# Graph convolution, layer norm and top-2 mixture-of-experts feed-forward

A Trainium2 kernel in raw Bass, and a series of changes to it. Each change is traced through the code, then its result is given.

The kernel handles 64 tiles of 128 rows in 16 quads, gathered into five routing groups of 8, 16, 16, 16 and 8 tiles. For each quad the vector and scalar engines normalise, the tensor engine transposes, convolves with ADJ and scores eight experts, and for each group the vector engine turns the top two scores into row indices. GpSimd scatters the normalised rows, split into high and low half-precision parts, to a DRAM buffer; 84 pairs of 128-row blocks then pass through the expert matmuls, and the results go back through YB and yrows to a gather and a weighted sum into X. The sync queue loads inputs and row chunks through the four-slot ring XB and stores the output, while the scalar queue stores YB, a three-slot ring. Every order between queues comes from counted semaphores.

## The inputs

The reference program's inputs, by name, type and shape:

~~~text
x: float32 [128, 64, 128]
adj: float32 [128, 64, 64]
L0_gnn_W_rel: float32 [128, 128]
L0_gnn_b_rel: float32 [128]
L0_gnn_W_root: float32 [128, 128]
L0_gnn_ln_gamma: float32 [128]
L0_gnn_ln_beta: float32 [128]
L0_ffn_Wg: float32 [8, 128]
L0_ffn_bg: float32 [8]
L0_ffn_W1: float32 [8, 512, 128]
L0_ffn_b1: float32 [8, 512]
L0_ffn_W2: float32 [8, 128, 512]
L0_ffn_b2: float32 [8, 128]
~~~

## The kernel

This version passes the check below. Parts that the changes do not touch are left out, as marked.

~~~python
import concourse.bass as bass
import concourse.mybir as mybir
from contextlib import ExitStack
F32 = mybir.dt.float32
F16 = mybir.dt.float16
I32 = mybir.dt.int32
ACT = mybir.ActivationFunctionType
ALU = mybir.AluOpType
AXX = mybir.AxisListType.X
P = 128
E = 8
HID = 512
C = HID // P
TILES = 64
GT = 4
GW = GT * P
NQ = TILES // GT
GS = (8, 16, 16, 16, 8)
G = len(GS)
T0 = [sum(GS[:g]) for g in range(G + 1)]
Q0 = [t // GT for t in T0]
NS = [2 * s + E for s in GS]
S0 = [sum(NS[:g]) for g in range(G + 1)]
P0 = [s // 2 for s in S0]
NP = P0[G]
NC = NP // 2
TM, NSM = max(GS), max(NS)
BW = 2 * P
CW = 2 * BW
XR, YR = 4, 3
EPS = 1e-5
XS = 4.0
W1S = 32.0
W2S = 64.0
HS = XS * W1S
YS = HS * W2S
NEG = -3.0e38
K_ID, K_ONE, K_M, K_E, K_BREL, K_BG, K_DESC, K_FIRST, K_GAM, K_BET, K_END = (
    0, 128, 256, 384, 512, 640, 648, 656, 656 + NSM, 657 + NSM, 658 + NSM)
H_ID, H_NEG1, H_NEG2, H_TRI, H_ONE, H_B2M, H_END = 0, 128, 256, 384, 512, 640, 768
START = {6: 2, 7: 5, 8: 8, 9: 11, 10: 15, 11: 19, 12: 23, 13: 27, 14: 32, 15: 37}
STATS = {2: 0, 3: 9, 4: 27}
ROUTE = {1: 0, 2: 17, 3: 33, 4: 43}
COMBINE = {0: 24, 1: 26, 2: 60, 3: 62, 4: 64, 5: 66, 6: 78, 7: 80, 8: 82, 9: 83}
def turns(n, j, ring):
    return len(range(j, n, ring))
def group_of(n, starts):
    return max(g for g in range(G) if starts[g] <= n)
def build(nc, x, adj, wgn, w1, w2, b1, b2, kf, kh, out):
    ctx = ExitStack()
    with ctx:
        def sb(name, shape, dt=F32):
            return ctx.enter_context(nc.sbuf_tensor(name, shape, dt))
        def pb(name, dt=F32):
            return ctx.enter_context(nc.psum_tensor(name, [P, 512], dt))
        def sem(name):
            return ctx.enter_context(nc.semaphore(name))
        rows = [nc.dram_tensor(f"rows{b}", [P * NSM, P], F32, kind="Internal").ap() for b in range(2)]
        yrows = [nc.dram_tensor(f"yrows{g}", [P * NS[g], P], F32, kind="Internal").ap() for g in range(G)]
        rows_p = [rows[g % 2][0:P * NS[g], :].rearrange("(p b) d -> p (b d)", p=P) for g in range(G)]
        yrows_p = [r.rearrange("(p b) d -> p (b d)", p=P) for r in yrows]
        KF = sb("KF", [P, K_END])
        KH = sb("KH", [P, H_END], F16)
        WGN = sb("WGN", [P, 2 * P + E])
        WF = sb("WF", [P, 2 * P + E])
        AF = sb("AF", [P, P])
        X = sb("X", [P, TILES * P])
        ADJ = sb("ADJ", [P, 4 * GW])
        YG = [sb("YG0", [P, 2 * TM * P]), sb("YG1", [P, 2 * TM * P])]
# ... lines 70 to 72 left out
        W2L = sb("W2L", [P, E * HID], F16)
        B2 = sb("B2", [P, E * P], F16)
        N4 = sb("N4", [P, 4 * GW])
        T4 = sb("T4", [P, 4 * GW])
        U4 = sb("U4", [P, 4 * GW])
        SCI, SHI = sb("SCI", [P, 2 * TILES]), sb("SHI", [P, 2 * TILES])
        SC1 = sb("SC1", [P, TILES])
        SCO, SHO = sb("SCO", [P, TILES]), sb("SHO", [P, TILES])
        STI, STO = sb("STI", [P, TM * 6]), sb("STO", [P, 2 * GT * 6])
        MEANI, MDIFI, VARI = sb("MEANI", [P, TM]), sb("MDIFI", [P, TM]), sb("VARI", [P, TM])
        MEANO, MDIFO, VARO = sb("MEANO", [P, 2 * GT]), sb("MDIFO", [P, 2 * GT]), sb("VARO", [P, 2 * GT])
        RAI, RTI = sb("RAI", [P, 2 * TM]), sb("RTI", [P, 2 * TM])
        RAO, RTO = sb("RAO", [P, 2 * GT]), sb("RTO", [P, 2 * GT])
        XHL = sb("XHL", [P, 2 * TM * 2 * P], F16)
        LG = sb("LG", [P, TILES * E])
        LG2 = sb("LG2", [P, TM * E])
        M1, M2, KM = sb("M1", [P, TM]), sb("M2", [P, TM]), sb("KM", [P, TM])
        EQ = sb("EQ", [P, TM * E])
        OH = sb("OH", [P, 2 * TM * E])
        DM, EX, DEN = sb("DM", [P, TM]), sb("EX", [P, TM]), sb("DEN", [P, TM])
        PR = sb("PR", [P, 2 * TILES])
        MK = sb("MK", [P, E * TM], F16)
        TOT, SC, POS = sb("TOT", [P, E * TM]), sb("SC", [P, E * TM]), sb("POS", [P, E * TM])
        CNT = sb("CNT", [P, E])
        CNI, PADI = sb("CNI", [P, E], I32), sb("PADI", [P, E], I32)
        PADF, PEND, SHF = sb("PADF", [P, E]), sb("PEND", [P, E]), sb("SHF", [P, E])
        SLF = sb("SLF", [P, 2 * TM])
        SLI, SLA, SLB = sb("SLI", [P, 2 * TM], I32), sb("SLA", [P, 2 * TM], I32), sb("SLB", [P, 2 * TM], I32)
        IDX = sb("IDX", [P, 2 * TILES], I32)
        BEF = sb("BEF", [1, NSM * (E - 1)])
        BES = sb("BES", [1, NSM])
        BEI = sb("BEI", [1, S0[G]], I32)
        XB = sb("XB", [P, XR * CW])
        YB = sb("YB", [P, YR * CW])
        XT = sb("XT", [P, 2 * 2 * BW], F16)
        HH = sb("HH", [P, 2 * C * BW], F16)
        HL = sb("HL", [P, 2 * C * BW], F16)
        B1R = XHL[:, :].bitcast(F32)
        B2F, BT = HL[:, :].bitcast(F32), HH[:, 0:E * P]
        ZW = NSM * P // 4
        ZERO = XB[:, 0:ZW]
        PH = [pb("PH0"), pb("PH1")]
        PX = pb("PX")
        PC = pb("PC")
        PY = [pb("PY0"), pb("PY1")]
        PA, PB = pb("PA"), pb("PB")
        WB = PX, *PY
        def banks(n):
            if n >= Q0[2]:
                return PA, PB, PC
            a, b = ((PA, PB), PH, (PA, PB), PH, (PA, PB), PY)[n]
            return a, b, b
        kf_in, wgn_in, kh_in = sem("kf_in"), sem("wgn_in"), sem("kh_in")
        x_in = [sem(f"x_in{g}") for g in range(G)]
        adj_zero, adj_in = sem("adj_zero"), [sem(f"adj_in{k}") for k in range(4)]
        w1_in, w2_in, b1_in, b2_in = sem("w1_in"), sem("w2_in"), sem("b1_in"), sem("b2_in")
        zero_made, zero_out = sem("zero_made"), [sem("zero_out0"), sem("zero_out1")]
        fold_made, fold_done, wf_made = sem("fold_made"), sem("fold_done"), sem("wf_made")
        w_done, whi_made, w_rest, wlo_made = sem("w_done"), sem("whi_made"), sem("w_rest"), sem("wlo_made")
        b2_zero, bt_made, b2_made = sem("b2_zero"), sem("bt_made"), sem("b2_made")
        dve_step, ones_made = sem("dve_step"), sem("ones_made")
        stats_made, sum_made = sem("stats_made"), sem("sum_made")
        h0_made, h0T_done, hT_made = sem("h0_made"), sem("h0T_done"), sem("hT_made")
        u_done, u_made, conv_done, conv_read = sem("u_done"), sem("u_made"), sem("conv_done"), sem("conv_read")
        scale_made, xn_made, xhi_made, xlo_made = sem("scale_made"), sem("xn_made"), sem("xhi_made"), sem("xlo_made")
        xnT_done, xnT_made, score_done, score_made = sem("xnT_done"), sem("xnT_made"), sem("score_done"), sem("score_made")
        gap_made, ex_made, mask_made, rank_done = sem("gap_made"), sem("ex_made"), sem("mask_made"), sem("rank_done")
        rank_used, slots_made, experts_made = sem("rank_used"), sem("slots_made"), sem("experts_made")
        scattered = [sem(f"scattered{g}") for g in range(G)]
        xb_in = [sem(f"xb_in{j}") for j in range(XR)]
        xT_done, xT_made = sem("xT_done"), sem("xT_made")
        ha_done, hb_done = sem("ha_done"), sem("hb_done")
        hia_made, hib_made, loa_made, lob_made = sem("hia_made"), sem("hib_made"), sem("loa_made"), sem("lob_made")
        y_done, y_made = sem("y_done"), sem("y_made")
        y_out = [sem(f"y_out{j}") for j in range(YR)]
        gathered = [sem(f"gathered{n}") for n in range(NQ)]
        combined, out_done = sem("combined"), sem("out_done")
        block = ctx.enter_context(nc.Block())
        def quad(t, n):
            return t[:, n % 4 * GW:(n % 4 + 1) * GW]
        def tile(t, k):
            return t[:, k * P:(k + 1) * P]
        def hi_lo(n):
            g = group_of(n, Q0)
            t = g % 2 * TM + (n - Q0[g]) * GT
            v = XHL[:, t * 2 * P:(t + GT) * 2 * P].rearrange("p (t s d) -> p s t d", s=2, d=P)
            return v[:, 0], v[:, 1]
        def chunk_cols(ch):
            g = group_of(2 * ch, P0)
            at = (2 * ch - P0[g]) * BW
            return g, slice(at, at + CW)
        @block.sync
        def _(sp):
            def load_adj(n):
                d = quad(ADJ, n).rearrange("p (t c) -> p t c", c=P)
                s = adj[:, n * GT * 64:(n + 1) * GT * 64].rearrange("p (t c) -> p t c", c=64)
                sp.dma_start(d[0:64, :, 0:64], s[0:64]).then_inc(adj_in[n % 4], 16)
                sp.dma_start(d[64:P, :, 64:P], s[64:P]).then_inc(adj_in[n % 4], 16)
            def load_x(g):
                a, b = T0[g] * P, T0[g + 1] * P
                sp.dma_start(X[:, a:b], x[:, a:b]).then_inc(x_in[g], 16)
            def load_rows(ch):
                g, c = chunk_cols(ch)
                if 2 * ch == P0[g]:
                    sp.wait_ge(scattered[g], 2 * GS[g] * 16)
                if ch >= XR:
                    sp.wait_ge(xT_done, 2 * (ch - XR) + 2)
                sp.dma_start(XB[:, ch % XR * CW:(ch % XR + 1) * CW], rows_p[g][:, c]).then_inc(xb_in[ch % XR], 16)
            def store_out(n):
                sp.wait_ge(combined, n + 1)
                sp.dma_start(out[:, n * GW:(n + 1) * GW], X[:, n * GW:(n + 1) * GW]).then_inc(out_done, 16)
            load_x(0)
            sp.dma_start(KF[:, :], kf[:, :]).then_inc(kf_in, 16)
            sp.dma_start(WGN[:, :], wgn[:, :]).then_inc(wgn_in, 16)
            sp.wait_ge(adj_zero, 1)
            load_adj(0)
            load_adj(1)
            load_x(1)
            sp.dma_start(KH[:, :], kh[:, :]).then_inc(kh_in, 16)
            load_adj(2)
            load_adj(3)
            for n in (4, 5):
                sp.wait_ge(conv_done, n - 3)
                load_adj(n)
            for b in range(2):
                sp.wait_ge(zero_out[b], 16)
            for ch in range(NC):
                load_rows(ch)
                for n, at in START.items():
                    if ch == at // 2 + 2:
                        sp.wait_ge(conv_done, n - 3)
                        load_adj(n)
                for n, at in COMBINE.items():
                    if ch == at // 2 + 6:
                        store_out(n)
            for n in range(NQ):
                if n not in COMBINE or COMBINE[n] // 2 + 6 >= NC:
                    store_out(n)
            sp.wait_ge(out_done, NQ * 16)
        @block.gpsimd
        def _(pool):
            nc.gpsimd.memset(ADJ[:, :], 0.0).then_inc(adj_zero, 1)
            nc.gpsimd.memset(ZERO, 0.0).then_inc(zero_made, 1)
            nc.gpsimd.memset(B2[:, :], 0.0).then_inc(b2_zero, 1)
            def scatter(g):
                pool.wait_ge(slots_made, g + 1)
                pool.wait_ge(xlo_made, Q0[g + 1])
                pool.wait_ge(xhi_made, Q0[g + 1])
                pool.wait_ge(zero_out[g % 2], 16)
                if g >= 2:
                    for j in range(XR):
                        pool.wait_ge(xb_in[j], 16 * turns(P0[g - 1] // 2, j, XR))
                for t in range(GS[g]):
                    for k in range(2):
                        col = 2 * T0[g] + k * GS[g] + t
                        src = (g % 2 * TM + t) * 2 * P
                        nc.gpsimd.indirect_dma_start(
                            rows[g % 2], bass.IndirectOffsetOnAxis(ap=IDX[:, col:col + 1], axis=0),
                            XHL[:, src:src + 2 * P].bitcast(F32), None).then_inc(scattered[g], 16)
            def gather(g):
                for j in range(YR):
                    pool.wait_ge(y_out[j], 16 * turns(P0[g + 1] // 2, j, YR))
                if g >= 2:
                    pool.wait_ge(combined, Q0[g - 1])
                for t in range(GS[g]):
                    for k in range(2):
                        col = 2 * T0[g] + k * GS[g] + t
                        dst = (t * 2 + k) * P
                        nc.gpsimd.indirect_dma_start(
                            YG[g % 2][:, dst:dst + P], None, yrows[g],
                            bass.IndirectOffsetOnAxis(ap=IDX[:, col:col + 1], axis=0)).then_inc(gathered[Q0[g] + t // GT], 16)
            scatter(0)
            scatter(1)
            gather(0)
            scatter(2)
            scatter(3)
            gather(1)
            scatter(4)
            gather(2)
            gather(3)
            gather(4)
            for n in range(NQ):
                pool.wait_ge(gathered[n], 2 * GT * 16)
        @block.vector
        def _(dve):
            steps = [0]
            def step(ins):
                ins.then_inc(dve_step, 1)
                steps[0] += 1
            def settle():
                dve.wait_ge(dve_step, steps[0])
            def once(ins):
                step(ins)
                settle()
            def guess(a, r, t):
                once(nc.vector.tensor_scalar(t.bitcast(I32), a.bitcast(I32), 1, None, ALU.logical_shift_right))
                once(nc.vector.tensor_scalar(r.bitcast(I32), t.bitcast(I32), -1.0, float(0x5F3759DF), ALU.mult, ALU.add))
            def newton(a, r, t):
                once(nc.vector.tensor_tensor(t, r, r, ALU.mult))
                once(nc.vector.scalar_tensor_tensor(t, t, -0.5, a, ALU.mult, ALU.mult))
                once(nc.vector.scalar_tensor_tensor(r, t, 1.5, r, ALU.add, ALU.mult))
            def moments(st, mean2, mdif, var):
                half = st.rearrange("p (k s) -> p s k", s=6)
                nc.vector.tensor_tensor(mean2, half[:, 1], half[:, 4], ALU.add)
                nc.vector.tensor_tensor(var, half[:, 2], half[:, 5], ALU.add)
                once(nc.vector.tensor_tensor(mdif, half[:, 1], half[:, 4], ALU.subtract))
                once(nc.vector.tensor_tensor(mdif, mdif, mdif, ALU.mult))
                once(nc.vector.scalar_tensor_tensor(var, mdif, P / 4.0, var, ALU.mult, ALU.add))
            def stats_in(g, i):
                if i == 0:
                    dve.wait_ge(x_in[g], 16)
                for k in range(GT * i, GT * i + GT):
                    step(nc.vector.bn_stats(STI[:, 6 * k:6 * k + 6], tile(X, T0[g] + k)))
            def scales_in_first(g):
                n = GS[g]
                settle()
                moments(STI[:, 0:6 * n], MEANI[:, 0:n], MDIFI[:, 0:n], VARI[:, 0:n])
                nc.vector.tensor_scalar(RAI[:, 0:n], VARI[:, 0:n], 1.0 / P, EPS, ALU.mult, ALU.add)
                once(nc.vector.tensor_scalar(RAI[:, n:2 * n], VARI[:, 0:n], (1.0 + EPS) / P, EPS * EPS, ALU.mult, ALU.add))
                a, r, t = RAI[:, 0:2 * n], SCI[:, 2 * T0[g]:2 * T0[g] + 2 * n], RTI[:, 0:2 * n]
                guess(a, r, t)
                newton(a, r, t)
            def scales_in_last(g):
                n, at = GS[g], 2 * T0[g]
                a, r, t = RAI[:, 0:2 * n], SCI[:, at:at + 2 * n], RTI[:, 0:2 * n]
                newton(a, r, t)
                newton(a, r, t)
                nc.vector.tensor_scalar(SC1[:, T0[g]:T0[g] + n], SCI[:, at:at + n], 1.0, None, ALU.add)
                for k in range(2):
                    ins = nc.vector.scalar_tensor_tensor(SHI[:, at + k * n:at + (k + 1) * n], MEANI[:, 0:n], -0.5,
                                                         SCI[:, at + k * n:at + (k + 1) * n], ALU.mult, ALU.mult)
                ins.then_inc(stats_made, 1)
                dve.wait_ge(stats_made, g + 1)
            def norm_in(n):
                g = group_of(n, Q0)
                if n >= 4:
                    dve.wait_ge(xnT_done, n - 3)
                    dve.wait_ge(xhi_made, n - 3)
                for k in range(GT):
                    t = n * GT + k
                    at = 2 * T0[g] + GS[g] + t - T0[g]
                    ins = nc.vector.tensor_scalar(quad(N4, n)[:, k * P:k * P + P - 1], X[:, t * P:t * P + P - 1],
                                                  SCI[:, at:at + 1], SHI[:, at:at + 1], ALU.mult, ALU.add)
                ins.then_inc(h0_made, 1)
            def residual(n):
                dve.wait_ge(conv_done, n + 1)
                dve.wait_ge(sum_made, n + 1)
                xv = X[:, n * GW:(n + 1) * GW]
                nc.vector.scalar_tensor_tensor(xv, banks(n)[0][:, :], 0.0, xv, ALU.max, ALU.add).then_inc(conv_read, 1)
                dve.wait_ge(conv_read, n + 1)
            def stats_out(n, i):
                for k in range(GT):
                    at = 6 * (GT * i + k)
                    step(nc.vector.bn_stats(STO[:, at:at + 6], tile(X, n * GT + k)))
            def scales_out_first(n, m):
                k = GT * m
                settle()
                moments(STO[:, 0:6 * k], MEANO[:, 0:k], MDIFO[:, 0:k], VARO[:, 0:k])
                once(nc.vector.tensor_scalar(RAO[:, 0:k], VARO[:, 0:k], 1.0 / P, EPS, ALU.mult, ALU.add))
                a, r, t = RAO[:, 0:k], SCO[:, n * GT:n * GT + k], RTO[:, 0:k]
                guess(a, r, t)
                newton(a, r, t)
            def scales_out_last(n, m):
                k = GT * m
                a, r, t = RAO[:, 0:k], SCO[:, n * GT:n * GT + k], RTO[:, 0:k]
                newton(a, r, t)
                newton(a, r, t)
                nc.vector.scalar_tensor_tensor(SHO[:, n * GT:n * GT + k], MEANO[:, 0:k], -0.5, r,
                                               ALU.mult, ALU.mult).then_inc(scale_made, m)
            def norm_out(n):
                dve.wait_ge(scale_made, n + 1)
                for k in range(GT):
                    t = n * GT + k
                    ins = nc.vector.tensor_scalar(quad(N4, n)[:, k * P:k * P + P - 1], X[:, t * P:t * P + P - 1],
                                                  SCO[:, t:t + 1], SHO[:, t:t + 1], ALU.mult, ALU.add)
                ins.then_inc(xn_made, 1)
            def split_low(n):
                dve.wait_ge(xhi_made, n + 1)
                hi, lo = hi_lo(n)
                nc.vector.scalar_tensor_tensor(lo, quad(N4, n).rearrange("p (t d) -> p t d", d=P), XS, hi,
                                               ALU.mult, ALU.subtract).then_inc(xlo_made, 1)
            def scores(n):
                dve.wait_ge(score_done, n + 1)
                src = banks(n)[0] if n < Q0[2] else PC
                nc.vector.tensor_copy(LG[:, n * GT * E:(n + 1) * GT * E], src[:, 0:GT * E]).then_inc(score_made, 1)
            def te(ap):
                return ap.rearrange("p (t e) -> p t e", e=E)
            def one_hot(m, src, top, oh):
                desc = KF[:, K_DESC:K_DESC + E].unsqueeze(1).to_broadcast([P, m, E])
                eq, km = te(EQ[:, 0:m * E]), KM[:, 0:m]
                once(nc.vector.tensor_reduce(top, te(src), AXX, ALU.max))
                once(nc.vector.tensor_tensor(eq, te(src), top.unsqueeze(2).to_broadcast([P, m, E]), ALU.is_equal))
                once(nc.vector.tensor_tensor(eq, eq, desc, ALU.mult))
                once(nc.vector.tensor_reduce(km, eq, AXX, ALU.max))
                once(nc.vector.tensor_tensor(te(oh), eq, km.unsqueeze(2).to_broadcast([P, m, E]), ALU.is_equal))
            def hots(m):
                return OH[:, 0:m * E], OH[:, TM * E:TM * E + m * E]
            def route_first(g):
                m = GS[g]
                dve.wait_ge(score_made, Q0[g + 1])
                one_hot(m, LG[:, T0[g] * E:T0[g + 1] * E], M1[:, 0:m], hots(m)[0])
            def route_second(g):
                m = GS[g]
                o1, o2 = hots(m)
                once(nc.vector.scalar_tensor_tensor(LG2[:, 0:m * E], o1, NEG, LG[:, T0[g] * E:T0[g + 1] * E], ALU.mult, ALU.add))
                one_hot(m, LG2[:, 0:m * E], M2[:, 0:m], o2)
                nc.vector.tensor_tensor(MK[:, 0:m * E].rearrange("p (e t) -> p t e", t=m), te(o1), te(o2),
                                        ALU.add).then_inc(mask_made, 1)
                nc.vector.tensor_tensor(DM[:, 0:m], M2[:, 0:m], M1[:, 0:m], ALU.subtract).then_inc(gap_made, 1)
            def route_slots(g):
                m = GS[g]
                tot, sc, pos = TOT[:, 0:m * E], SC[:, 0:m * E], POS[:, 0:m * E]
                def et(ap):
                    return ap.rearrange("p (e t) -> p e t", t=m)
                dve.wait_ge(rank_done, g + 1)
                once(nc.vector.tensor_copy(tot, PC[:, E * m:2 * E * m]))
# ... lines 389 to 398 left out
                once(nc.vector.tensor_tensor(SHF[:, :], SHF[:, :], et(sc)[:, :, m - 1], ALU.subtract))
                nc.vector.tensor_tensor(et(pos), et(pos), SHF[:, :].unsqueeze(2).to_broadcast([P, E, m]), ALU.add).then_inc(rank_used, 1)
                dve.wait_ge(rank_used, g + 1)
            def route_rows(g):
# ... lines 403 to 410 left out
                once(nc.vector.tensor_scalar(slb, sli, 7, None, ALU.logical_shift_right))
                nc.vector.scalar_tensor_tensor(IDX[:, 2 * T0[g]:2 * T0[g + 1]], sla, float(NS[g]), slb,
                                               ALU.mult, ALU.add).then_inc(slots_made, 1)
            def route_blocks(g):
                m, b = GS[g], NS[g]
                bef = BEF[:, 0:b * (E - 1)].rearrange("p (b e) -> p b e", e=E - 1)
                once(nc.vector.tensor_tensor(bef, KF[0:1, K_FIRST:K_FIRST + b].unsqueeze(2).to_broadcast([1, b, E - 1]),
                                             PEND[0:1, 0:E - 1].unsqueeze(1).to_broadcast([1, b, E - 1]), ALU.is_ge))
                once(nc.vector.tensor_reduce(BES[:, 0:b], bef, AXX, ALU.add))
                nc.vector.tensor_scalar(BEI[:, S0[g]:S0[g + 1]], BES[:, 0:b], float(P), None, ALU.mult).then_inc(experts_made, 1)
                p1 = PR[:, 2 * T0[g]:2 * T0[g] + m]
                dve.wait_ge(ex_made, g + 1)
                once(nc.vector.tensor_scalar(DEN[:, 0:m], EX[:, 0:m], 1.0, None, ALU.add))
                once(nc.vector.reciprocal(p1, DEN[:, 0:m]))
                once(nc.vector.tensor_tensor(PR[:, 2 * T0[g] + m:2 * T0[g] + 2 * m], EX[:, 0:m], p1, ALU.mult))
            def low_half(p, h):
                dve.wait_ge((hia_made, hib_made)[h], p + 1)
                at = (p % 2 * 2 + h) * 2 * BW
                nc.vector.scalar_tensor_tensor(HL[:, at:at + 2 * BW], PH[h][:, :], 0.0, HH[:, at:at + 2 * BW],
                                               ALU.max, ALU.subtract).then_inc((loa_made, lob_made)[h], 1)
            def combine(n):
                g = group_of(n, Q0)
                dve.wait_ge(gathered[n], 2 * GT * 16)
                for e in range(2):
                    for k in range(GT):
                        t = n * GT + k
                        y = tile(YG[g % 2], (t - T0[g]) * 2 + e)
                        pr = 2 * T0[g] + e * GS[g] + t - T0[g]
                        ins = nc.vector.scalar_tensor_tensor(tile(X, t), y, PR[:, pr:pr + 1], tile(X, t), ALU.mult, ALU.add)
                        if e == 0:
# ... lines 441 to 461 left out
            def pair_of_quads(n):
                for i in range(2):
                    residual(n + i)
                    stats_out(n + i, i)
                scales_out_first(n, 2)
                scales_out_last(n, 2)
                norm_out(n)
                norm_out(n + 1)
# ... lines 470 to 481 left out
            dve.wait_ge(bt_made, 1)
            nc.vector.scalar_tensor_tensor(B2[32:33, :], B2F[32:33, :], YS / 64.0, BT[32:33, :],
                                           ALU.mult, ALU.subtract).then_inc(b2_made, 1)
            pair_of_quads(2)
# ... lines 486 to 534 left out
        def _(act):
            def h0_make(n):
                g = group_of(n, Q0)
                act.wait_ge(stats_made, g + 1)
                act.wait_ge(xnT_done, n - 3)
                act.wait_ge(xlo_made, n - 3)
                for k in range(GT):
                    t = n * GT + k
                    at = 2 * T0[g] + GS[g] + t - T0[g]
                    ins = nc.scalar.activation(quad(N4, n)[:, k * P:k * P + P - 1], X[:, t * P:t * P + P - 1], ACT.Identity,
                                               bias=SHI[:, at:at + 1], scale=SCI[:, at:at + 1])
                ins.then_inc(h0_made, 1)
            def plus_norm(n):
                g = group_of(n, Q0)
                act.wait_ge(stats_made, g + 1)
                act.wait_ge(h0_made, n + 1)
                for k in range(GT):
                    t = n * GT + k
                    at = 2 * T0[g] + t - T0[g]
                    ins = nc.scalar.activation(tile(X, t), tile(X, t), ACT.Identity, bias=SHI[:, at:at + 1], scale=SC1[:, t:t + 1])
                ins.then_inc(sum_made, 1)
            def norm_out(n):
                act.wait_ge(scale_made, n + 1)
                for k in range(GT):
                    t = n * GT + k
                    ins = nc.scalar.activation(quad(N4, n)[:, k * P:k * P + P - 1], X[:, t * P:t * P + P - 1], ACT.Identity,
                                               bias=SHO[:, t:t + 1], scale=SCO[:, t:t + 1])
                ins.then_inc(xn_made, 1)
            def hT_copy(n):
                act.wait_ge(h0T_done, n + 1)
                if n >= 4:
                    act.wait_ge(score_done, n - 3)
                nc.scalar.copy(quad(T4, n), banks(n)[0][:, :]).then_inc(hT_made, 1)
            def u_copy(n):
                act.wait_ge(u_done, n + 1)
                nc.scalar.copy(quad(U4, n), banks(n)[1][:, :]).then_inc(u_made, 1)
            def split_high(n):
                act.wait_ge(xn_made, n + 1)
                g = group_of(n, Q0)
                if g >= 2:
                    act.wait_ge(scattered[g - 2], 2 * GS[g - 2] * 16)
                nc.scalar.activation(hi_lo(n)[0], quad(N4, n).rearrange("p (t d) -> p t d", d=P), ACT.Copy,
                                     scale=XS).then_inc(xhi_made, 1)
            def xnT_copy(n):
                act.wait_ge(xnT_done, n + 1)
                nc.scalar.copy(quad(T4, n), banks(n)[2][:, :]).then_inc(xnT_made, 1)
            def exp_gap(g):
                act.wait_ge(gap_made, g + 1)
                nc.scalar.activation(EX[:, 0:GS[g]], DM[:, 0:GS[g]], ACT.Exp).then_inc(ex_made, 1)
            def weight_high(c):
                act.wait_ge(w_done, c + 1)
                hi, s = (W1H, W1S) if c < E else (W2H, W2S)
                nc.scalar.mul(hi[:, c % E * HID:(c % E + 1) * HID], WB[c % 3][:, :], s).then_inc(whi_made, 1)
            def weight_low(c):
                act.wait_ge(w_rest, c + 1)
                lo, s = (W1L, W1S) if c < E else (W2L, W2S)
                nc.scalar.mul(lo[:, c % E * HID:(c % E + 1) * HID], WB[c % 3][:, :], s).then_inc(wlo_made, 1)
            def split_weights(first):
                for c in range(first, first + E):
                    weight_high(c)
                    if c > first:
                        weight_low(c - 1)
                weight_low(first + E - 1)
            def xT_copy(p):
                act.wait_ge(xT_done, p + 1)
                if p >= 2:
                    act.wait_ge(hb_done, p - 1)
                nc.scalar.copy(XT[:, p % 2 * 2 * BW:(p % 2 + 1) * 2 * BW], PX[:, 0:BW].bitcast(F16)).then_inc(xT_made, 1)
            def high_half(p, h):
                act.wait_ge((ha_done, hb_done)[h], p + 1)
                if p >= 2:
                    act.wait_ge(y_done, p - 1)
                at = (p % 2 * 2 + h) * 2 * BW
                nc.scalar.activation(HH[:, at:at + 2 * BW], PH[h][:, :], ACT.Relu).then_inc((hia_made, hib_made)[h], 1)
            def y_copy(p):
                ch = p // 2
                act.wait_ge(y_done, p + 1)
                if p % 2 == 0 and ch >= YR:
                    act.wait_ge(y_out[ch % YR], 16 * (ch // YR))
                at = ch % YR * CW + p % 2 * BW
                nc.scalar.mul(YB[:, at:at + BW], PY[p % 2][:, 0:BW], 1.0 / YS).then_inc(y_made, 1)
            def store_y(ch):
                g, c = chunk_cols(ch)
                act.wait_ge(y_made, 2 * ch + 2)
                act.dma_start(yrows_p[g][:, c], YB[:, ch % YR * CW:(ch % YR + 1) * CW]).then_inc(y_out[ch % YR], 16)
            act.wait_ge(x_in[0], 16)
            act.dma_start(B1R[0:1, :], b1[:, :]).then_inc(b1_in, 16)
            act.dma_start(YG[0][:, :], w1[:, :]).then_inc(w1_in, 16)
            act.dma_start(YG[1][:, :], w2[:, :]).then_inc(w2_in, 16)
            for r in (0, 32):
                act.dma_start(B2F[r:r + 1, :], b2[:, :]).then_inc(b2_in, 16)
            act.wait_ge(fold_done, 1)
            nc.scalar.copy(WF[:, :], PA[:, 0:2 * P + E]).then_inc(wf_made, 1)
            act.wait_ge(zero_made, 1)
            for b in range(2):
                act.dma_start(rows[b].rearrange("(p n b) d -> p n (b d)", p=P, n=4),
                              ZERO.unsqueeze(1).to_broadcast([P, 4, ZW])).then_inc(zero_out[b], 16)
            for g in (2, 3, 4):
                a, b = T0[g] * P, T0[g + 1] * P
                act.dma_start(X[:, a:b], x[:, a:b]).then_inc(x_in[g], 16)
            for n in (0, 1):
                hT_copy(n)
            for n in (0, 1):
                u_copy(n)
            for n in (0, 1):
                plus_norm(n)
            split_weights(0)
            for n in (0, 1):
                split_high(n)
            for n in (0, 1):
                xnT_copy(n)
            act.wait_ge(b2_zero, 1)
            act.wait_ge(b2_in, 32)
            nc.scalar.activation(B2[0:1, :], B2F[0:1, :], ACT.Copy, scale=YS / 64.0).then_inc(b2_made, 1)
            nc.scalar.activation(BT[32:33, :], B2F[32:33, :], ACT.Copy, scale=YS / 64.0).then_inc(bt_made, 1)
            exp_gap(0)
            for n in (2, 3):
                hT_copy(n)
            for n in (2, 3):
                u_copy(n)
            for n in (2, 3):
                plus_norm(n)
            split_weights(E)
# ... lines 658 to 680 left out
                for n, at in START.items():
                    if p == at + 5:
                        xnT_copy(n)
                    if p == at + 1:
                        u_copy(n)
                    if p == at:
                        h0_make(n)
                if p:
                    y_copy(p - 1)
                for n, at in START.items():
                    if p == at + 5:
                        split_high(n)
                    if p == at + 4:
                        norm_out(n)
                    if p == at + 1:
                        plus_norm(n)
                    if p == at:
                        hT_copy(n)
                for g, at in ROUTE.items():
                    if p == at + 2:
                        exp_gap(g)
            y_copy(NP - 1)
            store_y(NC - 1)
        @block.tensor
        def _(pe):
            ident, ident16 = KF[:, K_ID:K_ID + P], KH[:, H_ID:H_ID + P]
            def h0_transpose(n):
                pe.wait_ge(h0_made, n + 1)
                for k in range(GT):
                    last = nc.tensor.transpose(tile(banks(n)[0], k), tile(quad(N4, n), k), ident)
                last.then_inc(h0T_done, 1)
            def relation(n):
                pe.wait_ge(hT_made, n + 1)
                for k in range(GT):
                    last = nc.tensor.matmul(tile(banks(n)[1], k), tile(quad(T4, n), k), WF[:, 0:P], start=True, stop=True)
                last.then_inc(u_done, 1)
            def convolve(n):
                pe.wait_ge(u_made, n + 1)
                pe.wait_ge(adj_in[n % 4], 32 * (n // 4 + 1))
                for k in range(GT):
                    o = tile(banks(n)[0], k)
                    nc.tensor.matmul(o, tile(quad(T4, n), k), WF[:, P:2 * P], start=True, stop=False)
                    last = nc.tensor.matmul(o, tile(quad(ADJ, n), k), tile(quad(U4, n), k), start=False, stop=True)
                last.then_inc(conv_done, 1)
            def xn_transpose(n):
                pe.wait_ge(xn_made, n + 1)
                for k in range(GT):
                    last = nc.tensor.transpose(tile(banks(n)[2], k), tile(quad(N4, n), k), ident)
                last.then_inc(xnT_done, 1)
            def score(n):
                pe.wait_ge(xnT_made, n + 1)
                bank = banks(n)[0] if n < Q0[2] else PC
                if n < Q0[2]:
                    pe.wait_ge(conv_read, n + 1)
                for k in range(GT):
                    last = nc.tensor.matmul(bank[:, k * E:(k + 1) * E], tile(quad(T4, n), k), WF[:, 2 * P:2 * P + E], start=True, stop=True)
                last.then_inc(score_done, 1)
            def rank(g):
                m = GS[g] * E
                pe.wait_ge(mask_made, g + 1)
                nc.tensor.matmul(PC[:, 0:m], KH[:, H_TRI:H_TRI + P], MK[:, 0:m], start=True, stop=True)
                nc.tensor.matmul(PC[:, m:2 * m], KH[:, H_ONE:H_ONE + P], MK[:, 0:m], start=True, stop=True).then_inc(rank_done, 1)
            def weight_whole(c):
                if c >= 3:
                    pe.wait_ge(wlo_made, c - 2)
                w = slice(c % E * HID, (c % E + 1) * HID)
                if c < E:
                    nc.tensor.matmul(WB[c % 3][:, :], KF[:, K_M:K_M + P], YG[0][:, w], start=True, stop=False)
                    nc.tensor.matmul(WB[c % 3][:, :], KF[0:1, K_E:K_E + P], B1R[0:1, w], start=False, stop=True).then_inc(w_done, 1)
                else:
                    nc.tensor.matmul(WB[c % 3][:, :], ident, YG[1][:, w], start=True, stop=True).then_inc(w_done, 1)
            def weight_rest(c):
                pe.wait_ge(whi_made, c + 1)
                hi, neg = (W1H, H_NEG1) if c < E else (W2H, H_NEG2)
                nc.tensor.matmul(WB[c % 3][:, :], KH[:, neg:neg + P], hi[:, c % E * HID:(c % E + 1) * HID],
                                 start=False, stop=True, skip_group_check=True).then_inc(w_rest, 1)
            def split_weights(first):
                for c in range(first, first + E):
                    weight_whole(c)
                    if c > first:
                        weight_rest(c - 1)
                weight_rest(first + E - 1)
            def rows_transpose(p):
                ch = p // 2
                if p % 2 == 0:
                    pe.wait_ge(xb_in[ch % XR], 16 * (ch // XR + 1))
                if p:
                    pe.wait_ge(xT_made, p)
                px = PX[:, 0:BW].bitcast(F16)
                for t in range(2):
                    at = ch % XR * CW + p % 2 * BW + t * P
                    src = XB[:, at:at + P].bitcast(F16)
                    for s in range(2):
                        last = nc.tensor.transpose(px[:, s * BW + t * P:s * BW + (t + 1) * P], src[:, s * P:(s + 1) * P], ident16)
                last.then_inc(xT_done, 1)
            def expert(b):
                return pe.value_load(BEI[0:1, b:b + 1], min_val=0, max_val=(E - 1) * P)
            def hidden(p, es):
                pe.wait_ge(xT_made, p + 1)
# ... lines 780 to 793 left out
            def output(p, es):
# ... lines 795 to 798 left out
                for t in range(2):
                    py = PY[p % 2][:, t * P:(t + 1) * P]
                    nc.tensor.matmul(py, KH[:, H_B2M:H_B2M + P], B2[:, bass.ds(es[t], P)], start=True, stop=False)
                    for c in range(C):
                        at = (p % 2 * C + c) * BW + t * P
# ... lines 804 to 822 left out
            for n in (0, 1):
                convolve(n)
            pe.wait_ge(w1_in, 16)
            pe.wait_ge(b1_in, 16)
            pe.wait_ge(kh_in, 16)
            split_weights(0)
# ... lines 829 to 838 left out
            for n in (2, 3):
                convolve(n)
            pe.wait_ge(w2_in, 16)
            split_weights(E)
            for n in (2, 3):
# ... lines 844 to 862 left out
            for p in range(NP):
                if p in P0:
                    pe.wait_ge(experts_made, P0.index(p) + 1)
                if p + 1 < NP:
                    rows_transpose(p + 1)
                es = [expert(2 * p), expert(2 * p + 1)]
                hidden(p, es)
                for n, at in START.items():
                    if p == at + 5:
                        pe.wait_ge(score_made, n)
                        pe.wait_ge(rank_used, group_of(n, Q0))
                        xn_transpose(n)
                    if p == at + 1:
# ... lines 876 to 894 left out
def kernel(**inputs):
# ... lines 896 to 898 left out
    def c(a):
        return np.ascontiguousarray(a)
    a = {k: np.asarray(v) for k, v in inputs.items()}
    f32, f16 = np.float32, np.float16
# ... lines 903 to 921 left out
    arrays = {
        "x": c(a["x"].reshape(TILES, P, P).transpose(1, 0, 2).reshape(P, TILES * P)),
        "adj": c(a["adj"].reshape(TILES, 2, 64, 64).transpose(1, 3, 0, 2).reshape(P, TILES * 64)),
        "wgn": c(np.concatenate([a["L0_gnn_W_rel"], a["L0_gnn_W_root"], a["L0_ffn_Wg"].T], axis=1)),
        "w1": c(a["L0_ffn_W1"].transpose(2, 0, 1).reshape(P, E * HID)),
        "w2": c(a["L0_ffn_W2"].reshape(E, P, C, P).transpose(3, 0, 2, 1).reshape(P, E * HID)),
        "b1": c(a["L0_ffn_b1"].reshape(1, E * HID)),
        "b2": c(a["L0_ffn_b2"].reshape(1, E * P)),
        "kf": kf, "kh": kh,
    }
    nc = bacc.Bacc("TRN2", target_bir_lowering=False, num_devices=1)
    aps = {n: nc.dram_tensor("in_" + n, v.shape, mybir.dt.from_np(v.dtype), kind="ExternalInput").ap()
           for n, v in arrays.items()}
    out = nc.dram_tensor("out", (P, TILES * P), F32, kind="ExternalOutput").ap()
    build(nc, **aps, out=out)
    r = run_bass_kernel_spmd(nc, [{"in_" + n: v for n, v in arrays.items()}], core_ids=[0])
    res = r.results[0]["out"]
    return np.ascontiguousarray(res.reshape(P, TILES, P).transpose(1, 0, 2).reshape(a["x"].shape))
~~~

## The check

Each version is built for the chip and then run in the instruction-level simulator with its race detector on. The run must end, and the outputs must be finite and agree with the reference within bounds. A version can fail by a data race (a PSUM bank conflict among them), a semaphore race, a deadlock, NaN or inf, wrong values, a read of memory that it has not written, or a refusal by the build. The simulator fills memory that was never written with NaN and refuses most reads of bytes that still belong to an earlier tile.

## Change 1, to the kernel above

~~~diff
--- before.py
+++ after.py
@@ -181,19 +181,32 @@
             def store_out(n):
                 sp.wait_ge(combined, n + 1)
                 sp.dma_start(out[:, n * GW:(n + 1) * GW], X[:, n * GW:(n + 1) * GW]).then_inc(out_done, 16)
+            def zero_rows(b):
+                sp.wait_ge(zero_made, 1)
+                sp.dma_start(rows[b].rearrange("(p n b) d -> p n (b d)", p=P, n=4),
+                             ZERO.unsqueeze(1).to_broadcast([P, 4, ZW])).then_inc(zero_out[b], 16)
             load_x(0)
             sp.dma_start(KF[:, :], kf[:, :]).then_inc(kf_in, 16)
             sp.dma_start(WGN[:, :], wgn[:, :]).then_inc(wgn_in, 16)
             sp.wait_ge(adj_zero, 1)
             load_adj(0)
             load_adj(1)
+            sp.dma_start(B1R[0:1, :], b1[:, :]).then_inc(b1_in, 16)
             load_x(1)
             sp.dma_start(KH[:, :], kh[:, :]).then_inc(kh_in, 16)
+            sp.dma_start(YG[0][:, :], w1[:, :]).then_inc(w1_in, 16)
             load_adj(2)
             load_adj(3)
+            sp.dma_start(YG[1][:, :], w2[:, :]).then_inc(w2_in, 16)
+            for r in (0, 32):
+                sp.dma_start(B2F[r:r + 1, :], b2[:, :]).then_inc(b2_in, 16)
+            zero_rows(0)
             for n in (4, 5):
                 sp.wait_ge(conv_done, n - 3)
                 load_adj(n)
+            zero_rows(1)
+            for g in range(2, G):
+                load_x(g)
             for b in range(2):
                 sp.wait_ge(zero_out[b], 16)
             for ch in range(NC):
~~~

The change issues, on the sync queue, the loads of B1R, YG, B2F and X groups 2 to 4 and the zeroing of rows, leaving the scalar queue's transfers in place. Two things are to be checked: whether each wait on w1_in, w2_in, b1_in, b2_in, x_in and zero_out covers every transfer that increments it, and whether no transfer rewrites YG, X or rows while another access uses those bytes.

The scalar block keeps `act.dma_start(B1R[0:1, :], b1[:, :]).then_inc(b1_in, 16)`, and the sync block now issues the same transfer after `load_adj(1)`. So b1_in collects 32 while the tensor queue waits `pe.wait_ge(b1_in, 16)`. Likewise w1_in, w2_in, x_in[2] to x_in[4] and both zero_out collect 32 against waits of 16, and b2_in 64 against 32. The Trainium skill's page "DMA: Bandwidth & Descriptors" states that engine completions of two transfers on one semaphore can add up before either has landed. None of these waits covers both transfers.

B1R is a view of XHL, and both transfers write all 4096 floats of its partition 0. The scalar one waits only for x_in[0], raised by `load_x(0)`; the sync one follows `sp.wait_ge(adj_zero, 1)`. Neither waits for b1_in, and they sit on different queues.

The two writes of XHL are therefore unordered, and the later one can land on rows that split_high(0) has stored there. YG, B2F, X and rows are doubled too, but B1R is the first doubled transfer on either queue.

Verdict: it fails with a data race.

Result: the version failed with a data race.

~~~text
RaceCondition: Single-core race (core 0)
WRITE(XHL) without proper synchronization with prior op WRITE(XHL) that updates b1_in to 16, but this WRITE only waited on b1_in >= 0. Both are SDMA packets (numbered per (queue, engine) ring, over the whole run, in the order their producers registered them): prior is packets on HWDGE queue of Activation (qActDynamicHW) engines 0 (#0 on engine 0); current is packets on HWDGE queue of SP (qSPDynamicHW) engines 0 (#7 on engine 0): different DMA queues, and nothing but a waited semaphore orders packets across queues. Remedy: wait the earlier DMA's semaphore before issuing the later one.
[cut]
~~~

## Change 2, to the kernel above

~~~diff
--- before.py
+++ after.py
@@ -102,6 +102,7 @@
         BEF = sb("BEF", [1, NSM * (E - 1)])
         BES = sb("BES", [1, NSM])
         BEI = sb("BEI", [1, S0[G]], I32)
+        IDLE = sb("IDLE", [P, 1])
         XB = sb("XB", [P, XR * CW])
         YB = sb("YB", [P, YR * CW])
         XT = sb("XT", [P, 2 * 2 * BW], F16)
@@ -144,7 +145,7 @@
         ha_done, hb_done = sem("ha_done"), sem("hb_done")
         hia_made, hib_made, loa_made, lob_made = sem("hia_made"), sem("hib_made"), sem("loa_made"), sem("lob_made")
         y_done, y_made = sem("y_done"), sem("y_made")
-        y_out = [sem(f"y_out{j}") for j in range(YR)]
+        y_out = [sem(f"y_out{g}") for g in range(G)]
         gathered = [sem(f"gathered{n}") for n in range(NQ)]
         combined, out_done = sem("combined"), sem("out_done")
         block = ctx.enter_context(nc.Block())
@@ -181,19 +182,32 @@
             def store_out(n):
                 sp.wait_ge(combined, n + 1)
                 sp.dma_start(out[:, n * GW:(n + 1) * GW], X[:, n * GW:(n + 1) * GW]).then_inc(out_done, 16)
+            def zero_rows(b):
+                sp.wait_ge(zero_made, 1)
+                sp.dma_start(rows[b].rearrange("(p n b) d -> p n (b d)", p=P, n=4),
+                             ZERO.unsqueeze(1).to_broadcast([P, 4, ZW])).then_inc(zero_out[b], 16)
             load_x(0)
             sp.dma_start(KF[:, :], kf[:, :]).then_inc(kf_in, 16)
             sp.dma_start(WGN[:, :], wgn[:, :]).then_inc(wgn_in, 16)
             sp.wait_ge(adj_zero, 1)
             load_adj(0)
             load_adj(1)
+            sp.dma_start(B1R[0:1, :], b1[:, :]).then_inc(b1_in, 16)
             load_x(1)
             sp.dma_start(KH[:, :], kh[:, :]).then_inc(kh_in, 16)
+            sp.dma_start(YG[0][:, :], w1[:, :]).then_inc(w1_in, 16)
             load_adj(2)
             load_adj(3)
+            sp.dma_start(YG[1][:, :], w2[:, :]).then_inc(w2_in, 16)
+            for r in (0, 32):
+                sp.dma_start(B2F[r:r + 1, :], b2[:, :]).then_inc(b2_in, 16)
+            zero_rows(0)
             for n in (4, 5):
                 sp.wait_ge(conv_done, n - 3)
                 load_adj(n)
+            zero_rows(1)
+            for g in range(2, G):
+                load_x(g)
             for b in range(2):
                 sp.wait_ge(zero_out[b], 16)
             for ch in range(NC):
@@ -617,21 +631,10 @@
                 g, c = chunk_cols(ch)
                 act.wait_ge(y_made, 2 * ch + 2)
                 act.dma_start(yrows_p[g][:, c], YB[:, ch % YR * CW:(ch % YR + 1) * CW]).then_inc(y_out[ch % YR], 16)
-            act.wait_ge(x_in[0], 16)
-            act.dma_start(B1R[0:1, :], b1[:, :]).then_inc(b1_in, 16)
-            act.dma_start(YG[0][:, :], w1[:, :]).then_inc(w1_in, 16)
-            act.dma_start(YG[1][:, :], w2[:, :]).then_inc(w2_in, 16)
-            for r in (0, 32):
-                act.dma_start(B2F[r:r + 1, :], b2[:, :]).then_inc(b2_in, 16)
+            act.wait_ge(b2_zero, 1)
+            nc.scalar.activation(IDLE[:, :], B2[:, 0:1], ACT.Identity)
             act.wait_ge(fold_done, 1)
             nc.scalar.copy(WF[:, :], PA[:, 0:2 * P + E]).then_inc(wf_made, 1)
-            act.wait_ge(zero_made, 1)
-            for b in range(2):
-                act.dma_start(rows[b].rearrange("(p n b) d -> p n (b d)", p=P, n=4),
-                              ZERO.unsqueeze(1).to_broadcast([P, 4, ZW])).then_inc(zero_out[b], 16)
-            for g in (2, 3, 4):
-                a, b = T0[g] * P, T0[g + 1] * P
-                act.dma_start(X[:, a:b], x[:, a:b]).then_inc(x_in[g], 16)
             for n in (0, 1):
                 hT_copy(n)
             for n in (0, 1):
~~~

The change moves the early weight, bias, X and zeroing transfers from the scalar queue to the sync queue, adds an activation into IDLE, and gives y_out G entries. Two things are to be checked: whether the conv_done counts awaited before zero_rows(1) and load_x(g) can be reached without those transfers, and whether the activation's read of B2 is ordered against every write of those bytes.

Before its first wait on conv_done the sync queue issues X groups 0 and 1, KF, WGN, KH, four adj quads, B1R, both YG, B2F and `zero_rows(0)`, whose zero_made comes from a GpSimd memset that waits for nothing. The awaited counts are 1 and 2, raised by convolve(0) and convolve(1). Those need u_made 1 and 2 and 32 on adj_in[0] and adj_in[1], for tiles 0 to 7. They stand before `pe.wait_ge(w1_in, 16)`, and u_copy stands before `split_weights(0)`. X groups 2 to 4 begin at tile 24, and rows[1] is first used by scatter(1). Neither count needs the later transfers.

B2[:, 0:1] has three writers: the memset that raises b2_zero, the scalar write of B2[0:1, :], and the vector write of B2[32:33, :]. The read waits for b2_zero. The scalar write comes later on the scalar queue, which the Trainium skill's page "PSUM — Partial Sum Buffer" calls strict FIFO, and behind hT_copy(0)'s wait for h0T_done, which the tensor queue raises after its wait for wf_made, raised by a scalar copy that follows the read. The vector write waits for bt_made, raised later still on that queue.

All y_out uses index 0 to 2, so entries 3 and 4 stay idle.

Verdict: it passes the check.

Result: the version passed the check.

## Change 3, to the kernel above

~~~diff
--- before.py
+++ after.py
@@ -42,8 +42,6 @@
 STATS = {2: 0, 3: 9, 4: 27}
 ROUTE = {1: 0, 2: 17, 3: 33, 4: 43}
 COMBINE = {0: 24, 1: 26, 2: 60, 3: 62, 4: 64, 5: 66, 6: 78, 7: 80, 8: 82, 9: 83}
-def turns(n, j, ring):
-    return len(range(j, n, ring))
 def group_of(n, starts):
     return max(g for g in range(G) if starts[g] <= n)
 def build(nc, x, adj, wgn, w1, w2, b1, b2, kf, kh, out):
@@ -144,7 +142,7 @@
         ha_done, hb_done = sem("ha_done"), sem("hb_done")
         hia_made, hib_made, loa_made, lob_made = sem("hia_made"), sem("hib_made"), sem("loa_made"), sem("lob_made")
         y_done, y_made = sem("y_done"), sem("y_made")
-        y_out = [sem(f"y_out{j}") for j in range(YR)]
+        y_out = [sem(f"y_out{g}") for g in range(G)]
         gathered = [sem(f"gathered{n}") for n in range(NQ)]
         combined, out_done = sem("combined"), sem("out_done")
         block = ctx.enter_context(nc.Block())
@@ -221,7 +219,7 @@
                 pool.wait_ge(zero_out[g % 2], 16)
                 if g >= 2:
                     for j in range(XR):
-                        pool.wait_ge(xb_in[j], 16 * turns(P0[g - 1] // 2, j, XR))
+                        pool.wait_ge(xb_in[j], 16 * len([ch for ch in range(P0[g - 1] // 2) if ch % XR == j]))
                 for t in range(GS[g]):
                     for k in range(2):
                         col = 2 * T0[g] + k * GS[g] + t
@@ -230,8 +228,7 @@
                             rows[g % 2], bass.IndirectOffsetOnAxis(ap=IDX[:, col:col + 1], axis=0),
                             XHL[:, src:src + 2 * P].bitcast(F32), None).then_inc(scattered[g], 16)
             def gather(g):
-                for j in range(YR):
-                    pool.wait_ge(y_out[j], 16 * turns(P0[g + 1] // 2, j, YR))
+                pool.wait_ge(y_out[g], 16 * (NS[g] // 4))
                 if g >= 2:
                     pool.wait_ge(combined, Q0[g - 1])
                 for t in range(GS[g]):
@@ -610,13 +607,14 @@
                 ch = p // 2
                 act.wait_ge(y_done, p + 1)
                 if p % 2 == 0 and ch >= YR:
-                    act.wait_ge(y_out[ch % YR], 16 * (ch // YR))
+                    g = group_of(2 * (ch - YR), P0)
+                    act.wait_ge(y_out[g], 16 * (ch - YR - P0[g] // 2 + 1))
                 at = ch % YR * CW + p % 2 * BW
                 nc.scalar.mul(YB[:, at:at + BW], PY[p % 2][:, 0:BW], 1.0 / YS).then_inc(y_made, 1)
             def store_y(ch):
                 g, c = chunk_cols(ch)
                 act.wait_ge(y_made, 2 * ch + 2)
-                act.dma_start(yrows_p[g][:, c], YB[:, ch % YR * CW:(ch % YR + 1) * CW]).then_inc(y_out[ch % YR], 16)
+                act.dma_start(yrows_p[g][:, c], YB[:, ch % YR * CW:(ch % YR + 1) * CW]).then_inc(y_out[g], 16)
             act.wait_ge(x_in[0], 16)
             act.dma_start(B1R[0:1, :], b1[:, :]).then_inc(b1_in, 16)
             act.dma_start(YG[0][:, :], w1[:, :]).then_inc(w1_in, 16)
@@ -701,6 +699,8 @@
                         exp_gap(g)
             y_copy(NP - 1)
             store_y(NC - 1)
+            for g in range(G):
+                act.wait_ge(y_out[g], 16 * (NS[g] // 4))
         @block.tensor
         def _(pe):
             ident, ident16 = KF[:, K_ID:K_ID + P], KH[:, H_ID:H_ID + P]
~~~

The change counts the yrows stores with one y_out semaphore per group instead of one per YB slot, and adds final waits on them. Two things are to be checked: whether the y_out[g] count awaited in y_copy can be reached only once the store of chunk ch - YR has finished, and whether 16 * (NS[g] // 4) equals the total that store_y adds for group g.

`store_y(ch)` now adds 16 to y_out[g], so chunks 0 to 5 all count on y_out[0], and its only wait is on y_made. Before chunk 3 refills slot 0 of YB, y_copy(6) computes g = 0 and waits for 16 * (3 - 3 - 0 + 1) = 16. After the loop `y_copy(NP - 1)` and `store_y(NC - 1)` are the only copy and store that remain, so the loop stores chunk 40 by the iteration of y_copy(82). At that pace store_y(1) is issued before y_copy(6), and store_y(2) needs no copy after y_copy(5). The Trainium skill's page "DMA: Bandwidth & Descriptors" states that a store's 16 increments come from engines that finish independently. A count of 16 can mix completions of several chunks, so it does not name the store of chunk 0.

P0 is 0, 12, 32, 52, 72, 84, which gives 6, 10, 10, 10 and 6 chunks. NS[g] // 4 gives the same, so the totals of 96 and 160 in gather and at the end are exact.

The fault is the wait in y_copy(6): it can pass after different stores, and `nc.scalar.mul` then overwrites YB columns 0 to 255 while chunk 0 is still being read.

Verdict: it fails with a semaphore race.

Result: the version failed with a semaphore race.

~~~text
SemaphoreRace: Activation (I-3190) waits for semaphore $175 y_out0 >= 16, which can be met by Activation (I-3106) (incremented it to 16) and also by Activation (I-3185) (incremented it to 48): on hardware the wait may pass after either.
~~~
